# Pool-engine setup of padding, ones rows and the value tile, and the waits by Sync and TensorE that depend on it, in a raw-Bass adaLN attention and mixture-of-experts block

A Trainium2 kernel in raw Bass, reviewed for correctness before it was run.

## The reference

~~~python
import numpy as np
import jax
import jax.numpy as jnp
def _softmax(x, axis=-1):
    return jax.nn.softmax(x, axis=axis)
def _gelu(x):
    return jax.nn.gelu(x, approximate=True)
def _silu(x):
    return jax.nn.silu(x)
def _sigmoid(x):
    return jax.nn.sigmoid(x)
def _layernorm(x, axis=-1, eps=1e-05):
    m = jnp.mean(x, axis=axis, keepdims=True)
    v = jnp.var(x, axis=axis, keepdims=True)
    return (x - m) / jnp.sqrt(v + eps)
def _scatter_add(tgt, idx, src, axis=0):
    return tgt.at[idx].add(src)
def _segment_sum(src, seg, n):
    return jax.ops.segment_sum(src, seg, n)
kernel_name = 'mk_adaln_d1_jaxref_r8_554dfc'
def setup_inputs(seed: int=0):
    np.random.seed(seed)
    _w = jnp.asarray
    def _L0_attn_setup():
        import jax, jax.numpy as jnp
        import numpy as np
        B, S, D = (2, 256, 128)
        H = 16
        HD = D // H
        def _rope_tables(seq_len, head_dim, dtype):
            pos = jnp.arange(seq_len, dtype=dtype)
            inv = jnp.power(10000.0, -2.0 * jnp.arange(head_dim // 2, dtype=dtype) / head_dim)
            ang = pos[:, None] * inv[None, :]
            cos_pos = jnp.repeat(jnp.cos(ang), 2, axis=-1)
            sin_pos = jnp.repeat(jnp.sin(ang), 2, axis=-1)
            return (cos_pos, sin_pos)
        def _rotate_half_interleaved(x):
            x2 = jnp.stack([-x[..., 1::2], x[..., 0::2]], axis=-1)
            return x2.reshape(x.shape)
        key = jax.random.key(seed)
        ks = jax.random.split(key, 4)
        scale = 1.0 / np.sqrt(D)
        return {'hidden_states': jax.random.normal(ks[0], (B, S, D), jnp.float32), 'Wq': jax.random.normal(ks[1], (D, D), jnp.float32) * scale, 'bq': jnp.zeros((D,), jnp.float32), 'Wk': jax.random.normal(ks[2], (D, D), jnp.float32) * scale, 'bk': jnp.zeros((D,), jnp.float32), 'Wv': jax.random.normal(ks[3], (D, D), jnp.float32) * scale, 'bv': jnp.zeros((D,), jnp.float32)}
    _L0_attn_in = _L0_attn_setup()
    def _L0_ffn_setup():
        import jax, jax.numpy as jnp
        import numpy as np
        import math
        GOLDEN_CENTER = 1.0 / math.e
        GOLDEN_LOWER = 0.5 - math.log(4.0 / 3.0)
        GOLDEN_UPPER = 0.5
        B, T, D = (4, 256, 128)
        E = 8
        I = 512 // (E // 2)
        def _routing_weights(x, Wr, temperature):
            inh = jax.nn.sigmoid(x @ Wr / temperature)
            in_zone = (inh >= GOLDEN_LOWER) & (inh <= GOLDEN_UPPER)
            dist = jnp.abs(inh - GOLDEN_CENTER)
            w = jnp.exp(-dist / 0.1) * in_zone.astype(x.dtype)
            wsum = w.sum(axis=-1, keepdims=True)
            no_expert = wsum < 1e-08
            fb = jnp.exp(-dist / 0.3)
            _, top2 = jax.lax.top_k(fb, 2)
            fb_mask = jax.nn.one_hot(top2, E, dtype=x.dtype).sum(axis=-2)
            fb_w = fb * fb_mask
            fb_w = fb_w / jnp.clip(fb_w.sum(axis=-1, keepdims=True), 1e-08)
            w = jnp.where(no_expert, fb_w, w)
            wsum = w.sum(axis=-1, keepdims=True)
            return w / jnp.clip(wsum, 1e-08)
        key = jax.random.key(seed)
        k = jax.random.split(key, 6)
        s_d = 1.0 / math.sqrt(D)
        s_i = 1.0 / math.sqrt(I)
        return {'x': jax.random.normal(k[0], (B, T, D), jnp.float32), 'Wg': jax.random.normal(k[1], (E, D, I), jnp.float32) * s_d, 'Wu': jax.random.normal(k[2], (E, D, I), jnp.float32) * s_d, 'Wd': jax.random.normal(k[3], (E, I, D), jnp.float32) * s_i, 'Wr': jax.random.normal(k[4], (D, E), jnp.float32) * s_d, 'temperature': jnp.ones((1,), jnp.float32)}
    _L0_ffn_in = _L0_ffn_setup()
    _L0_c = _w((lambda *s: np.random.randn(*s).astype(np.float32) * 0.05)(1, 128))
    _L0_wmod = _w((lambda *s: np.random.randn(*s).astype(np.float32) * 0.05)(128, 6 * 128) * 128 ** (-0.5))
    _d = {'L0_attn_hidden_states': _L0_attn_in['hidden_states'], 'L0_attn_Wq': _L0_attn_in['Wq'], 'L0_attn_bq': _L0_attn_in['bq'], 'L0_attn_Wk': _L0_attn_in['Wk'], 'L0_attn_bk': _L0_attn_in['bk'], 'L0_attn_Wv': _L0_attn_in['Wv'], 'L0_attn_bv': _L0_attn_in['bv'], 'L0_ffn_Wg': _L0_ffn_in['Wg'], 'L0_ffn_Wu': _L0_ffn_in['Wu'], 'L0_ffn_Wd': _L0_ffn_in['Wd'], 'L0_ffn_Wr': _L0_ffn_in['Wr'], 'L0_ffn_temperature': _L0_ffn_in['temperature'], 'L0_c': _L0_c, 'L0_wmod': _L0_wmod}
    _x0 = _d['L0_attn_hidden_states']
    _d['L0_attn_hidden_states'] = jax.random.normal(jax.random.fold_in(jax.random.key(seed), 1), (1, 2048, 128), dtype=_x0.dtype)
    del _x0
    return _d
def reference(L0_attn_hidden_states, L0_attn_Wq, L0_attn_bq, L0_attn_Wk, L0_attn_bk, L0_attn_Wv, L0_attn_bv, L0_ffn_Wg, L0_ffn_Wu, L0_ffn_Wd, L0_ffn_Wr, L0_ffn_temperature, L0_c, L0_wmod):
    def _L0_attn_ref(hidden_states, Wq, bq, Wk, bk, Wv, bv):
        import jax, jax.numpy as jnp
        import numpy as np
        B, S, D = (2, 256, 128)
        H = 16
        HD = D // H
        def _rope_tables(seq_len, head_dim, dtype):
            pos = jnp.arange(seq_len, dtype=dtype)
            inv = jnp.power(10000.0, -2.0 * jnp.arange(head_dim // 2, dtype=dtype) / head_dim)
            ang = pos[:, None] * inv[None, :]
            cos_pos = jnp.repeat(jnp.cos(ang), 2, axis=-1)
            sin_pos = jnp.repeat(jnp.sin(ang), 2, axis=-1)
            return (cos_pos, sin_pos)
        def _rotate_half_interleaved(x):
            x2 = jnp.stack([-x[..., 1::2], x[..., 0::2]], axis=-1)
            return x2.reshape(x.shape)
        b, s, d = hidden_states.shape
        q = hidden_states @ Wq + bq
        k = hidden_states @ Wk + bk
        v = hidden_states @ Wv + bv
        q = q.reshape(b, s, H, HD).transpose(0, 2, 1, 3)
        k = k.reshape(b, s, H, HD).transpose(0, 2, 1, 3)
        v = v.reshape(b, s, H, HD).transpose(0, 2, 1, 3)
        cos_pos, sin_pos = _rope_tables(s, HD, hidden_states.dtype)
        q = q * cos_pos + _rotate_half_interleaved(q) * sin_pos
        k = k * cos_pos + _rotate_half_interleaved(k) * sin_pos
        scores = jnp.einsum('bhqd,bhkd->bhqk', q, k) / jnp.sqrt(jnp.asarray(HD, hidden_states.dtype))
        probs = jax.nn.softmax(scores, axis=-1)
        ctx = jnp.einsum('bhqk,bhkd->bhqd', probs, v)
        ctx = ctx.transpose(0, 2, 1, 3).reshape(b, s, d)
        return ctx
    def _L0_ffn_ref(x, Wg, Wu, Wd, Wr, temperature):
        import jax, jax.numpy as jnp
        import numpy as np
        import math
        GOLDEN_CENTER = 1.0 / math.e
        GOLDEN_LOWER = 0.5 - math.log(4.0 / 3.0)
        GOLDEN_UPPER = 0.5
        B, T, D = (4, 256, 128)
        E = 8
        I = 512 // (E // 2)
        def _routing_weights(x, Wr, temperature):
            inh = jax.nn.sigmoid(x @ Wr / temperature)
            in_zone = (inh >= GOLDEN_LOWER) & (inh <= GOLDEN_UPPER)
            dist = jnp.abs(inh - GOLDEN_CENTER)
            w = jnp.exp(-dist / 0.1) * in_zone.astype(x.dtype)
            wsum = w.sum(axis=-1, keepdims=True)
            no_expert = wsum < 1e-08
            fb = jnp.exp(-dist / 0.3)
            _, top2 = jax.lax.top_k(fb, 2)
            fb_mask = jax.nn.one_hot(top2, E, dtype=x.dtype).sum(axis=-2)
            fb_w = fb * fb_mask
            fb_w = fb_w / jnp.clip(fb_w.sum(axis=-1, keepdims=True), 1e-08)
            w = jnp.where(no_expert, fb_w, w)
            wsum = w.sum(axis=-1, keepdims=True)
            return w / jnp.clip(wsum, 1e-08)
        weights = _routing_weights(x, Wr, temperature)
        gate = jnp.einsum('btd,edi->beti', x, Wg)
        up = jnp.einsum('btd,edi->beti', x, Wu)
        h = jax.nn.silu(gate) * up
        e_out = jnp.einsum('beti,eid->betd', h, Wd)
        out = jnp.einsum('bte,betd->btd', weights, e_out)
        return out
    x = L0_attn_hidden_states
    mod = (_silu(L0_c) @ L0_wmod).reshape(L0_c.shape[0], 6, 1, -1)
    sa, ca, ga, sb, cb, gb = (mod[:, 0], mod[:, 1], mod[:, 2], mod[:, 3], mod[:, 4], mod[:, 5])
    ga = (2 * (ga >= 0) - 1) * jnp.maximum(jnp.abs(ga), 0.25)
    gb = (2 * (gb >= 0) - 1) * jnp.maximum(jnp.abs(gb), 0.25)
    h = _layernorm(x, axis=-1) * (1 + ca) + sa
    x = x + ga * _L0_attn_ref(h, L0_attn_Wq, L0_attn_bq, L0_attn_Wk, L0_attn_bk, L0_attn_Wv, L0_attn_bv)
    h = _layernorm(x, axis=-1) * (1 + cb) + sb
    x = x + gb * _L0_ffn_ref(h, L0_ffn_Wg, L0_ffn_Wu, L0_ffn_Wd, L0_ffn_Wr, L0_ffn_temperature)
    return x
_drawn_inputs = setup_inputs
def setup_inputs(seed=0):
    import zlib
    import numpy as np
    out = dict(_drawn_inputs(seed))
    spreads = {'L0_attn_bq': (0.0, 0.8), 'L0_attn_bk': (0.0, 0.8), 'L0_attn_bv': (0.0, 0.296)}
    factors = {'L0_attn_Wq': 4.054, 'L0_attn_Wk': 3.741, 'L0_attn_Wv': 3.631}
    for name, (base, spread) in spreads.items():
        noise = np.random.default_rng([zlib.crc32(name.encode()), seed]).standard_normal(out[name].shape)
        drawn = base * np.exp(spread * noise) if base else spread * noise
        out[name] = jnp.asarray(drawn.astype(out[name].dtype))
    for name, factor in factors.items():
        out[name] = (out[name] * factor).astype(out[name].dtype)
    return out
~~~

## The kernel before

This version failed with a data race:

~~~text
RaceCondition: Serialization hazard (Pool instruction with Q7 core 4 writing SBUF partitions 64-79 then Pool instruction with Q7 core 0 writing SBUF partitions 64-79): the earlier instruction is Pool instruction #7 and engine Pool is only synchronized with Pool instructions through #6 when the current instruction issues; two Q7 cores both reading, or both writing, the same 16 SBUF partitions at the same time can corrupt data and hang the Pool engine (seen on trn2 hardware). Make the Pool engine wait for the earlier instruction's completion before it issues the current one.
Earlier instruction:
I-336 :  PL Memset wait:S[gch]>=2 out=[dt.float32@v_head_set+8:[[1024, 128], [32, 32]]] mode=Const constant=1065353216  update:S[gch]++1
Current instruction:
I-337 :  PL Memset out=[dt.bfloat16@m_q_set+262144:[[4096, 32], [1, 4096]]] mode=Const constant=0  update:S[pad_ok]++1
~~~

~~~python
from contextlib import ExitStack
import numpy as np
import concourse.bass as bass
from concourse import mybir
F32 = mybir.dt.float32
BF16 = mybir.dt.bfloat16
ACT = mybir.ActivationFunctionType
ALU = mybir.AluOpType
AX_X = mybir.AxisListType.X
P = 128
D = 128
S = 2048
H = 16
HD = D // H
NT = S // P
BANK = 512
NB = S // BANK
TPB = BANK // P
E = 8
EI = 128
EPS = 1e-5
SCALE = 1.0 / float(np.sqrt(np.float32(HD)))
SPLITS = 3
BLOCK = HD * SPLITS
ROWS = BLOCK * SPLITS
SHIFT_ROW = 96
SCORE_ROWS = SHIFT_ROW
LEAD = 4
PRO = NT + LEAD
PAIR = 2 * NT
EB, MB, ACC, AUX = 0, 3, 6, 7
RING = 3
PSLOTS = 4
MOPS = 4
def previous(k):
    return k - RING if k >= RING else {0: -2, 1: -1, 2: -3}[k]
def adaln_block(nc, x, wq, bq, wk, bk, wv, bv, wg, wu, wd, wr, temp, c, wmod, cos_t, sin_t, ident, tri, out):
    with ExitStack() as ctx:
        def sb(name, shape, dt=F32):
            return ctx.enter_context(nc.sbuf_tensor(name, shape, dt))
        def sem(name):
            return ctx.enter_context(nc.semaphore(name))
        split_dram = nc.dram_tensor("qk_split_scratch", [2, D, SPLITS, S], BF16).ap()
        ps = ctx.enter_context(nc.psum_tensor("ps", [P, 8, BANK], F32))
        x_sb = sb("x_sb", [P, NT, D])
        w_sb = sb("w_sb", [P, 5, D])
        b_row = sb("b_row", [1, 5, D])
        b_col = sb("b_col", [P, 4])
        id_f = sb("id_f", [P, P])
        id_b = sb("id_b", [P, P], BF16)
        ones_row = sb("ones_row", [1, P])
        wmod_sb = sb("wmod_sb", [P, 6 * D])
        cs = sb("cs", [P, 8])
        silu_b = sb("silu_b", [P, P])
        mod = sb("mod", [P, 6])
        gate_raw = sb("gate_raw", [P, 2, D])
        gate_sgn = sb("gate_sgn", [P, 2, D])
        gate_abs = sb("gate_abs", [P, 2, D])
        gate = sb("gate", [P, 2, D])
        wg_sb = sb("wg_sb", [P, E, EI])
        wu_sb = sb("wu_sb", [P, E, EI])
        wd_sb = sb("wd_sb", [P, E, D])
        wr_sb = sb("wr_sb", [P, E])
        temp_sb = sb("temp_sb", [P, 2])
        tri_sb = sb("tri_sb", [P, E, E])
        stats = sb("stats", [P, NT, 6])
        mv = sb("mv", [P, NT, 2])
        var_e = sb("var_e", [P, NT])
        mhalf = sb("mhalf", [P, NT])
        rstd = sb("rstd", [P, NT])
        z_sb = sb("z_sb", [P, NT, D])
        hT = sb("hT", [P, S])
        v_sb = sb("v_sb", [P, NT, D])
        parts = sb("parts", [P, 2, SPLITS, S], BF16)
        m_q = sb("m_q", [P, 2, S], BF16)
        m_k = sb("m_k", [P, 2, S], BF16)
        e_q = sb("e_q", [P, 2, S], BF16)
        e_k = sb("e_k", [P, 2, S], BF16)
        probs = sb("probs", [P, PSLOTS, S])
        v_head = sb("v_head", [P, 2, NT, 32])
        m_part = sb("m_part", [P, 2, NT, NB])
        m_neg = sb("m_neg", [P, NT])
        m_rest = sb("m_rest", [P, NT])
        m_split = sb("m_split", [P, SPLITS * NT], BF16)
        mT = sb("mT", [SPLITS * NT, P], BF16)
        cx = sb("cx", [P, BANK])
        rsum = sb("rsum", [P, TPB, NB])
        ctx_sb = sb("ctx_sb", [P, NT, D])
        cos_sb, sin_sb = probs[:, 0, :], probs[:, 1, :]
        qk_f = probs[:, 2, :]
        qk_t = probs[:, 3, :]
        rt = sb("rt", [P, 14, NT * E])
        cmp = sb("cmp", [P, 2, NT * E * E])
        rs2 = sb("rs2", [P, 8, NT])
        sg = [probs[:, 0, i * BANK:(i + 1) * BANK] for i in range(2)]
        hh = [probs[:, 1, i * BANK:(i + 1) * BANK] for i in range(2)]
        y_sb = probs[:, 2, :].rearrange("p (t d) -> p t d", d=D)
        o_sb = probs[:, 3, :].rearrange("p (t d) -> p t d", d=D)
        names = ("x_in w_in b_in c_in mod_in t_in f_in id_in  ones dch ach pch gch "
                 "stat_ok rstd_ok z_ok zT hT_ok w_rot col_mm col_ok mod_mm mod_ok gate_mm silu_ok "
                 "e1 proj rope part1 rest1 part2 part3 split_out vproj v_ok "
                 "setm0 setm1 sete0 sete1 shift0 shift1 pad_ok "
                 "s_full p_done m_full m_done pv_done m_ready mT_mm mT_ok cx_ok cxT ctx_ok vh_ok "
                 "x1_ok stat2_ok rstd2_ok z2_ok zT2 hT2_ok log_mm sig_in sig_e wexp_in wexp route_ok "
                 "gu_mm silu_done h_ok down_mm comb_ok y_ok out_ok")
        s = {n: sem(n) for n in names.split()}
        def W(eng, name, value):
            if isinstance(value, int) and value <= 0:
                return
            eng.wait_ge(s[name], value)
        block = ctx.enter_context(nc.Block())
        def operand_rows(sp, dst_q, dst_k, b, h, done):
            h8 = h * HD
            qs = split_dram[0, bass.ds(h8, HD)] if not isinstance(h, int) else split_dram[0, h8:h8 + HD]
            ks = split_dram[1, bass.ds(h8, HD)] if not isinstance(h, int) else split_dram[1, h8:h8 + HD]
            for i in range(SPLITS):
                rows = slice(i * BLOCK, (i + 1) * BLOCK)
                sp.dma_start(dst_q[rows, b, :],
                             qs[:, i:i + 1, :].broadcast_to([HD, SPLITS, S])).then_inc(s[done], 16)
                sp.dma_start(dst_k[rows, b, :], ks.rearrange("d j n -> (d j) n")).then_inc(s[done], 16)
        SET = 2 * SPLITS * 16
        @block.sync
        def _(sp):
            for i in range(4):
                t = slice(i * TPB, (i + 1) * TPB)
                sp.dma_start(x_sb[:, t, :], x[0].rearrange("(t p) d -> p t d", p=P)[:, t, :]).then_inc(s["x_in"], 16)
            sp.dma_start(cos_sb, cos_t).then_inc(s["t_in"], 16)
            sp.dma_start(sin_sb, sin_t).then_inc(s["t_in"], 16)
            sp.dma_start(wg_sb[:], wg.rearrange("e d i -> d e i")).then_inc(s["f_in"], 16)
            sp.dma_start(wu_sb[:], wu.rearrange("e d i -> d e i")).then_inc(s["f_in"], 16)
            sp.dma_start(wd_sb[:], wd.rearrange("e i d -> i e d")).then_inc(s["f_in"], 16)
            sp.dma_start(wr_sb[:], wr).then_inc(s["f_in"], 16)
            sp.dma_start(temp_sb[:, 0:1], temp.rearrange("(a b) -> a b", a=1).broadcast_to([P, 1])).then_inc(s["f_in"], 16)
            sp.dma_start(tri_sb[:], tri).then_inc(s["f_in"], 16)
            for qk in range(2):
                W(sp, "part3", NB * (qk + 1))
                W(sp, "part2", NB * (qk + 1))
                W(sp, "part1", NB * (qk + 1))
                sp.dma_start(split_dram[qk], parts[:, qk]).then_inc(s["split_out"], 16)
            W(sp, "split_out", 32)
            operand_rows(sp, m_q, m_k, 0, 0, "setm0")
            operand_rows(sp, m_q, m_k, 1, 1, "setm1")
            operand_rows(sp, e_q, e_k, 0, 0, "sete0")
            def shift_rows(h, b):
                W(sp, "mT_ok", h + 1)
                sp.dma_start(e_q[SHIFT_ROW:SHIFT_ROW + SPLITS, b, :].rearrange("i (t p) -> i t p", p=P),
                             mT[:]).then_inc(s[f"shift{b}"], 16)
            shift_rows(0, 0)
            def pair(p, last=False):
                if not last:
                    W(sp, "m_done", (2 * p + 1) * NT * NB)
                    operand_rows(sp, m_q, m_k, 0, 2 * p + 2, "setm0")
                W(sp, "pv_done", 2 * p * NT)
                operand_rows(sp, e_q, e_k, 1, 2 * p + 1, "sete1")
                shift_rows(2 * p + 1, 1)
                if not last:
                    W(sp, "m_done", (2 * p + 2) * NT * NB)
                    operand_rows(sp, m_q, m_k, 1, 2 * p + 3, "setm1")
                    W(sp, "pv_done", (2 * p + 1) * NT)
                    operand_rows(sp, e_q, e_k, 0, 2 * p + 2, "sete0")
                    shift_rows(2 * p + 2, 0)
            loop_pairs(sp, pair)
            W(sp, "out_ok", NB)
            for i in range(NB):
                t = slice(i * TPB, (i + 1) * TPB)
                sp.dma_start(out[0].rearrange("(t p) d -> p t d", p=P)[:, t, :], o_sb[:, t, :]).then_inc(s["y_ok"], 16)
            W(sp, "y_ok", 16 * NB)
        @block.gpsimd
        def _(pool):
            nc.gpsimd.memset(mhalf[:], -0.5).then_inc(s["gch"], 1)
            nc.gpsimd.memset(v_head[:], 0.0).then_inc(s["gch"], 1)
            W(pool, "gch", 2)
            nc.gpsimd.memset(v_head[:, :, :, HD:HD + 1], 1.0).then_inc(s["gch"], 1)
            for buf in (m_q, m_k):
                nc.gpsimd.memset(buf[64:96, :, :], 0.0).then_inc(s["pad_ok"], 1)
            for buf in (e_q, e_k):
                nc.gpsimd.memset(buf[64:128, :, :], 0.0).then_inc(s["pad_ok"], 1)
            W(pool, "pad_ok", 4)
            nc.gpsimd.memset(e_k[SHIFT_ROW:SHIFT_ROW + SPLITS, :, :], 1.0).then_inc(s["pad_ok"], 1)
            W(pool, "stat_ok", 1)
            nc.gpsimd.tensor_tensor(rstd[:], var_e[:], mhalf[:], ALU.pow).then_inc(s["rstd_ok"], 1)
            W(pool, "v_ok", NB)
            W(pool, "gch", 3)
            def pair(p, last=False):
                for b in range(2):
                    h = 2 * p + b
                    W(pool, "pv_done", (h - 1) * NT)
                    src = v_sb[:, :, h * HD:(h + 1) * HD] if isinstance(h, int) else v_sb[:, :, bass.ds(h * HD, HD)]
                    nc.gpsimd.tensor_copy(v_head[:, b, :, 0:HD], src).then_inc(s["vh_ok"], 1)
            loop_pairs(pool, pair)
            W(pool, "stat2_ok", 1)
            nc.gpsimd.tensor_tensor(rstd[:], var_e[:], mhalf[:], ALU.pow).then_inc(s["rstd2_ok"], 1)
        @block.scalar
        def _(act):
            act.dma_start(cs[:, 0:1], c.rearrange("a d -> d a")).then_inc(s["c_in"], 16)
            act.dma_start(wmod_sb[:], wmod).then_inc(s["mod_in"], 16)
            act.dma_start(id_f[:], ident).then_inc(s["id_in"], 16)
            for i, w in ((0, wq), (2, wk), (4, wv)):
                act.dma_start(w_sb[:, i, :], w).then_inc(s["w_in"], 16)
            for i, b in ((0, bq), (2, bk), (4, bv)):
                act.dma_start(b_row[0:1, i, :], b.rearrange("(a d) -> a d", a=1)).then_inc(s["b_in"], 16)
            W(act, "c_in", 16)
            nc.scalar.activation(cs[:, 1:2], cs[:, 0:1], ACT.Exp, scale=-1.0).then_inc(s["e1"], 1)
            W(act, "id_in", 16)
            nc.scalar.copy(id_b[:], id_f[:]).then_inc(s["ach"], 1)
            W(act, "mod_ok", 1)
            for n in range(NB):
                W(act, "zT", n + 1)
                nc.scalar.activation(hT[:, n * BANK:(n + 1) * BANK], ps[:, n, :], ACT.Identity,
                                     bias=mod[:, 0:1], scale=mod[:, 1:2]).then_inc(s["hT_ok"], 1)
            for n in range(NB):
                W(act, "vproj", n + 1)
                nc.scalar.copy(v_sb[:, n * TPB:(n + 1) * TPB, :],
                               ps[:, 4 + n, :].rearrange("p (t d) -> p t d", d=D)).then_inc(s["v_ok"], 1)
            for qk in range(2):
                for n in range(NB):
                    col = slice(n * BANK, (n + 1) * BANK)
                    W(act, "rope", qk * NB + n + 1)
                    nc.scalar.copy(parts[:, qk, 0, col], qk_f[:, col]).then_inc(s["part1"], 1)
                    W(act, "rest1", qk * NB + n + 1)
                    nc.scalar.copy(parts[:, qk, 1, col], qk_t[:, col]).then_inc(s["part2"], 1)
            def shift_copy(h):
                W(act, "mT_mm", h + 1)
                W(act, f"shift{(h - 1) % 2}", 16 * ((h - 1) // 2 + 1)) if isinstance(h, int) else None
                nc.scalar.copy(mT[:], ps[0:SPLITS * NT, AUX, 0:P // 2].bitcast(BF16)).then_inc(s["mT_ok"], 1)
            W(act, "part3", 2 * NB)
            shift_copy(0)
            def pair(p, last=False):
                for k in range(PAIR):
                    step = p * PAIR + k
                    if k in (PAIR // 2 - 2, PAIR - 2) and not (last and k > NT):
                        b = 1 if k < NT else 0
                        h = 2 * p + (1 if k < NT else 2)
                        W(act, "mT_mm", h + 1)
                        W(act, f"shift{1 - b}", 16 * (p + 1))
                        nc.scalar.copy(mT[:], ps[0:SPLITS * NT, AUX, 0:P // 2].bitcast(BF16)).then_inc(s["mT_ok"], 1)
                    W(act, "pv_done", step - PSLOTS + 1)
                    for j in range(NB):
                        q = 4 * k + j
                        W(act, "s_full", p * PAIR * NB + q + 1)
                        nc.scalar.activation(probs[:, k % PSLOTS, j * BANK:(j + 1) * BANK],
                                             ps[:, EB + q % RING, :], ACT.Exp, scale=SCALE).then_inc(s["p_done"], 1)
                    if k % NT == 0 and not (isinstance(p, int) and p == 0 and k == 0):
                        h = 2 * p + k // NT - 1
                        W(act, "pv_done", (h + 1) * NT)
                        W(act, "cxT", h)
                        nc.scalar.copy(cx[:], ps[:, ACC, :]).then_inc(s["cx_ok"], 1)
            loop_pairs(act, pair)
            W(act, "pv_done", H * NT)
            W(act, "cxT", H - 1)
            nc.scalar.copy(cx[:], ps[:, ACC, :]).then_inc(s["cx_ok"], 1)
            for n in range(NB):
                W(act, "zT2", n + 1)
                nc.scalar.activation(hT[:, n * BANK:(n + 1) * BANK], ps[:, n, :], ACT.Identity,
                                     bias=mod[:, 3:4], scale=mod[:, 4:5]).then_inc(s["hT2_ok"], 1)
            W(act, "sig_in", 1)
            nc.scalar.activation(rt[:, 1], rt[:, 0], ACT.Exp).then_inc(s["sig_e"], 1)
            W(act, "wexp_in", 1)
            nc.scalar.activation(rt[:, 5], rt[:, 4], ACT.Exp, scale=-1.0 / 0.1).then_inc(s["wexp"], 1)
            nc.scalar.activation(rt[:, 6], rt[:, 4], ACT.Exp, scale=-1.0 / 0.3).then_inc(s["wexp"], 1)
            for n in range(NB * E):
                W(act, "gu_mm", n + 1)
                W(act, "h_ok", n - 1)
                nc.scalar.activation(sg[n % 2], ps[:, 2 * (n % 2), :], ACT.Silu).then_inc(s["silu_done"], 1)
        @block.vector
        def _(dve):
            count = [0]
            def link(ins):
                count[0] += 1
                ins.then_inc(s["dch"], 1)
                dve.wait_ge(s["dch"], count[0])
            nc.vector.memset(ones_row[:], 1.0).then_inc(s["ones"], 1)
            for n in range(NB):
                W(dve, "x_in", 16 * NB)
                for t in range(n * TPB, (n + 1) * TPB):
                    last = nc.vector.bn_stats(stats[:, t, :], x_sb[:, t, :])
            link(last)
            for t in range(NT):
                last = nc.vector.bn_aggr(mv[:, t, :], stats[:, t, :])
            link(last)
            nc.vector.tensor_scalar(var_e[:], mv[:, :, 1], EPS, None, ALU.add).then_inc(s["stat_ok"], 1)
            W(dve, "e1", 1)
            link(nc.vector.tensor_scalar(cs[:, 2:3], cs[:, 1:2], 1.0, None, ALU.add))
            link(nc.vector.reciprocal(cs[:, 3:4], cs[:, 2:3]))
            link(nc.vector.tensor_tensor(cs[:, 4:5], cs[:, 0:1], cs[:, 3:4], ALU.mult))
            nc.vector.tensor_copy(silu_b[:], cs[:, 4:5].broadcast_to([P, P])).then_inc(s["silu_ok"], 1)
            W(dve, "w_in", 48)
            W(dve, "b_in", 48)
            for i in (0, 2):
                for src, dst in ((w_sb[:, i, :], w_sb[:, i + 1, :]), (b_row[0:1, i, :], b_row[0:1, i + 1, :])):
                    sv = src.rearrange("p (m e) -> p m e", e=2)
                    dv = dst.rearrange("p (m e) -> p m e", e=2)
                    nc.vector.tensor_scalar(dv[:, :, 0], sv[:, :, 1], -1.0, None, ALU.mult).then_inc(s["w_rot"], 1)
                    nc.vector.tensor_copy(dv[:, :, 1], sv[:, :, 0]).then_inc(s["w_rot"], 1)
            W(dve, "rstd_ok", 1)
            for t in range(NT):
                nc.vector.tensor_scalar(z_sb[:, t, :], x_sb[:, t, :], mv[:, t, 0:1], rstd[:, t:t + 1],
                                        ALU.subtract, ALU.mult).then_inc(s["z_ok"], 1)
            W(dve, "mod_mm", 1)
            link(nc.vector.tensor_copy(mod[:], ps[:, 7, 0:6]))
            nc.vector.tensor_scalar(mod[:].rearrange("p (a b) -> p a b", b=3)[:, :, 1],
                                    mod[:].rearrange("p (a b) -> p a b", b=3)[:, :, 1], 1.0, None,
                                    ALU.add).then_inc(s["mod_ok"], 1)
            W(dve, "gate_mm", 1)
            link(nc.vector.tensor_copy(gate_raw[:], ps[:, 6, 0:2 * D].rearrange("p (a d) -> p a d", a=2)))
            W(dve, "col_mm", 1)
            nc.vector.tensor_copy(b_col[:], ps[:, 5, 0:4]).then_inc(s["col_ok"], 1)
            link(nc.vector.tensor_scalar(gate_abs[:], gate_raw[:], -1.0, None, ALU.mult))
            link(nc.vector.tensor_tensor(gate_abs[:], gate_abs[:], gate_raw[:], ALU.max))
            link(nc.vector.tensor_scalar(gate_abs[:], gate_abs[:], 0.25, None, ALU.max))
            link(nc.vector.tensor_scalar(gate_sgn[:], gate_raw[:], 0.0, 2.0, ALU.is_ge, ALU.mult))
            link(nc.vector.tensor_scalar(gate_sgn[:], gate_sgn[:], -1.0, None, ALU.add))
            link(nc.vector.tensor_tensor(gate[:], gate_sgn[:], gate_abs[:], ALU.mult))
            W(dve, "col_ok", 1)
            W(dve, "t_in", 32)
            for qk in range(2):
                for n in range(NB):
                    i = qk * NB + n
                    col = slice(n * BANK, (n + 1) * BANK)
                    W(dve, "proj", i + 1)
                    bank = 2 * (i % 2)
                    W(dve, "part2", i - NB + 1)
                    link(nc.vector.scalar_tensor_tensor(qk_f[:, col], ps[:, bank, :], b_col[:, 2 * qk:2 * qk + 1],
                                                        cos_sb[:, col], ALU.add, ALU.mult))
                    link(nc.vector.scalar_tensor_tensor(qk_t[:, col], ps[:, bank + 1, :], b_col[:, 2 * qk + 1:2 * qk + 2],
                                                        sin_sb[:, col], ALU.add, ALU.mult))
                    nc.vector.tensor_tensor(qk_f[:, col], qk_f[:, col], qk_t[:, col], ALU.add).then_inc(s["rope"], 1)
                    W(dve, "part1", i + 1)
                    nc.vector.tensor_tensor(qk_t[:, col], qk_f[:, col], parts[:, qk, 0, col],
                                            ALU.subtract).then_inc(s["rest1"], 1)
                    W(dve, "part2", i + 1)
                    nc.vector.tensor_tensor(parts[:, qk, 2, col], qk_t[:, col], parts[:, qk, 1, col],
                                            ALU.subtract).then_inc(s["part3"], 1)
            base = count[0]
            def chain(ins, h, n):
                ins.then_inc(s["dch"], 1)
                dve.wait_ge(s["dch"], base + h * MOPS + n + 1)
            def max_step(m, b, k, before=0):
                for j in range(NB):
                    W(dve, "m_full", m * NB + j + 1)
                    nc.vector.tensor_reduce(m_part[:, b, k % NT, j:j + 1], ps[:, MB + (NB * before + j) % RING, :],
                                            AX_X, ALU.max).then_inc(s["m_done"], 1)
            def max_head(h, b):
                W(dve, "m_done", (h + 1) * NT * NB)
                W(dve, "mT_mm", h)
                chain(nc.vector.tensor_reduce(m_neg[:], m_part[:, b], AX_X, ALU.max, negate=True), h, 0)
                chain(nc.vector.tensor_copy(m_split[:, 0:NT], m_neg[:]), h, 1)
                chain(nc.vector.tensor_tensor(m_rest[:], m_neg[:], m_split[:, 0:NT], ALU.subtract), h, 2)
                chain(nc.vector.tensor_copy(m_split[:, NT:2 * NT], m_rest[:]), h, 3)
                nc.vector.tensor_tensor(m_split[:, 2 * NT:3 * NT], m_rest[:], m_split[:, NT:2 * NT],
                                        ALU.subtract).then_inc(s["m_ready"], 1)
            def normalise(h):
                W(dve, "cxT", h + 1)
                aux = ps[:, AUX, :].rearrange("p (c j r) -> p c j r", c=TPB, r=32)
                nc.vector.reciprocal(rsum[:], aux[:, :, :, HD]).then_inc(s["pch"], 1)
                W(dve, "pch", h + 1)
                dst = ctx_sb[:, :, h * HD:(h + 1) * HD] if isinstance(h, int) else ctx_sb[:, :, bass.ds(h * HD, HD)]
                nc.vector.tensor_tensor(dst.rearrange("p (j c) d -> p c j d", c=TPB), aux[:, :, :, 0:HD],
                                        rsum[:].unsqueeze(3).broadcast_to([P, TPB, NB, HD]),
                                        ALU.mult).then_inc(s["ctx_ok"], 1)
            for m in range(PRO):
                max_step(m, m // NT, m, m)
                if m == NT - 1:
                    max_head(0, 0)
            def pair(p, last=False):
                for k in range(PAIR):
                    m = k + PRO
                    if not last or m < PAIR:
                        max_step(p * PAIR + m, (m // NT) % 2, m, k)
                        if m % NT == NT - 1:
                            max_head(2 * p + m // NT, (m // NT) % 2)
                    if k % NT == 2 and not (isinstance(p, int) and p == 0 and k == 2):
                        normalise(2 * p + k // NT - 1)
            loop_pairs(dve, pair)
            normalise(H - 1)
            count[0] = base + H * MOPS
            W(dve, "ctx_ok", H)
            link(nc.vector.tensor_tensor(ctx_sb[:], ctx_sb[:], gate[:, 0:1, :].broadcast_to([P, NT, D]), ALU.mult))
            link(nc.vector.tensor_tensor(x_sb[:], x_sb[:], ctx_sb[:], ALU.add))
            for t in range(NT):
                last = nc.vector.bn_stats(stats[:, t, :], x_sb[:, t, :])
            link(last)
            for t in range(NT):
                last = nc.vector.bn_aggr(mv[:, t, :], stats[:, t, :])
            link(last)
            nc.vector.tensor_scalar(var_e[:], mv[:, :, 1], EPS, None, ALU.add).then_inc(s["stat2_ok"], 1)
            W(dve, "f_in", 96)
            link(nc.vector.reciprocal(temp_sb[:, 1:2], temp_sb[:, 0:1]))
            W(dve, "rstd2_ok", 1)
            for t in range(NT):
                nc.vector.tensor_scalar(z_sb[:, t, :], x_sb[:, t, :], mv[:, t, 0:1], rstd[:, t:t + 1],
                                        ALU.subtract, ALU.mult).then_inc(s["z2_ok"], 1)
            def te(i):
                return rt[:, i].rearrange("p (t e) -> p t e", e=E)
            def wide(a):
                return a.unsqueeze(2).broadcast_to([P, NT, E])
            W(dve, "log_mm", 1)
            nc.vector.tensor_scalar(rt[:, 0], ps[:, 7, 0:NT * E], temp_sb[:, 1:2], -1.0, ALU.mult,
                                    ALU.mult).then_inc(s["sig_in"], 1)
            W(dve, "sig_e", 1)
            link(nc.vector.tensor_scalar(rt[:, 2], rt[:, 1], 1.0, None, ALU.add))
            link(nc.vector.reciprocal(rt[:, 3], rt[:, 2]))
            lower = float(0.5 - np.log(4.0 / 3.0))
            center = float(1.0 / np.e)
            link(nc.vector.tensor_scalar(rt[:, 0], rt[:, 3], -center, None, ALU.add))
            link(nc.vector.tensor_scalar(rt[:, 1], rt[:, 0], -1.0, None, ALU.mult))
            nc.vector.tensor_tensor(rt[:, 4], rt[:, 0], rt[:, 1], ALU.max).then_inc(s["wexp_in"], 1)
            link(nc.vector.tensor_scalar(rt[:, 7], rt[:, 3], lower, None, ALU.is_ge))
            link(nc.vector.tensor_scalar(rt[:, 8], rt[:, 3], 0.5, None, ALU.is_le))
            link(nc.vector.tensor_tensor(rt[:, 7], rt[:, 7], rt[:, 8], ALU.mult))
            W(dve, "wexp", 2)
            link(nc.vector.tensor_tensor(rt[:, 9], rt[:, 5], rt[:, 7], ALU.mult))
            link(nc.vector.tensor_reduce(rs2[:, 0], te(9), AX_X, ALU.add))
            link(nc.vector.tensor_scalar(rs2[:, 1], rs2[:, 0], 1e-8, None, ALU.is_lt))
            link(nc.vector.tensor_scalar(rs2[:, 2], rs2[:, 1], -1.0, 1.0, ALU.mult, ALU.add))
            mine = te(6).unsqueeze(3).broadcast_to([P, NT, E, E])
            other = te(6).unsqueeze(2).broadcast_to([P, NT, E, E])
            cm = [cmp[:, i].rearrange("p (t a b) -> p t a b", a=E, b=E) for i in range(2)]
            link(nc.vector.tensor_tensor(cm[0], other, mine, ALU.is_gt))
            link(nc.vector.tensor_tensor(cm[1], other, mine, ALU.is_equal))
            link(nc.vector.tensor_tensor(cm[1], cm[1], tri_sb[:].unsqueeze(1).broadcast_to([P, NT, E, E]), ALU.mult))
            link(nc.vector.tensor_tensor(cmp[:, 0], cmp[:, 0], cmp[:, 1], ALU.add))
            link(nc.vector.tensor_reduce(rt[:, 10], cmp[:, 0].rearrange("p (t b) -> p t b", b=E), AX_X, ALU.add))
            link(nc.vector.tensor_scalar(rt[:, 11], rt[:, 10], 2.0, None, ALU.is_lt))
            link(nc.vector.tensor_tensor(rt[:, 11], rt[:, 11], rt[:, 6], ALU.mult))
            link(nc.vector.tensor_reduce(rs2[:, 3], te(11), AX_X, ALU.add))
            link(nc.vector.tensor_scalar(rs2[:, 3], rs2[:, 3], 1e-8, None, ALU.max))
            link(nc.vector.reciprocal(rs2[:, 4], rs2[:, 3]))
            link(nc.vector.tensor_tensor(te(11), te(11), wide(rs2[:, 4]), ALU.mult))
            link(nc.vector.tensor_tensor(te(11), te(11), wide(rs2[:, 1]), ALU.mult))
            link(nc.vector.tensor_tensor(te(9), te(9), wide(rs2[:, 2]), ALU.mult))
            link(nc.vector.tensor_tensor(rt[:, 9], rt[:, 9], rt[:, 11], ALU.add))
            link(nc.vector.tensor_reduce(rs2[:, 5], te(9), AX_X, ALU.add))
            link(nc.vector.tensor_scalar(rs2[:, 5], rs2[:, 5], 1e-8, None, ALU.max))
            link(nc.vector.reciprocal(rs2[:, 6], rs2[:, 5]))
            link(nc.vector.tensor_tensor(te(12), te(9), wide(rs2[:, 6]), ALU.mult))
            def combine(n):
                W(dve, "down_mm", n + 1)
                W(dve, "comb_ok", TPB * n)
                e, tb = n % E, n // E
                for c in range(TPB):
                    t = tb * TPB + c
                    src = ps[:, 4 + n % 2, c * D:(c + 1) * D]
                    wt = te(12)[:, t, e:e + 1]
                    if e == 0:
                        last = nc.vector.tensor_scalar(y_sb[:, t, :], src, wt, None, ALU.mult)
                    else:
                        last = nc.vector.scalar_tensor_tensor(y_sb[:, t, :], src, wt, y_sb[:, t, :], ALU.mult, ALU.add)
                    last.then_inc(s["comb_ok"], 1)
                if e == E - 1:
                    W(dve, "comb_ok", TPB * (n + 1))
                    t = slice(tb * TPB, (tb + 1) * TPB)
                    link(nc.vector.tensor_tensor(y_sb[:, t, :], y_sb[:, t, :],
                                                 gate[:, 1:2, :].broadcast_to([P, TPB, D]), ALU.mult))
                    nc.vector.tensor_tensor(o_sb[:, t, :], x_sb[:, t, :], y_sb[:, t, :], ALU.add).then_inc(s["out_ok"], 1)
            for n in range(NB * E):
                W(dve, "silu_done", n + 1)
                W(dve, "down_mm", n - 1)
                nc.vector.tensor_tensor(hh[n % 2], sg[n % 2], ps[:, 2 * (n % 2) + 1, :], ALU.mult).then_inc(s["h_ok"], 1)
                if n >= 1:
                    combine(n - 1)
            combine(NB * E - 1)
        @block.tensor
        def _(pe):
            mm = nc.tensor.matmul
            W(pe, "id_in", 16)
            W(pe, "silu_ok", 1)
            W(pe, "mod_in", 16)
            for i in range(6):
                last = mm(ps[:, 7, i:i + 1], wmod_sb[:, i * D:(i + 1) * D], cs[:, 4:5], start=True, stop=True)
            last.then_inc(s["mod_mm"], 1)
            for i, g in enumerate((2, 5)):
                last = mm(ps[:, 6, i * D:(i + 1) * D], silu_b[:], wmod_sb[:, g * D:(g + 1) * D], start=True, stop=True)
            last.then_inc(s["gate_mm"], 1)
            W(pe, "w_rot", 8)
            W(pe, "ones", 1)
            for i in range(4):
                last = mm(ps[:, 5, i:i + 1], b_row[0:1, i, :], ones_row[0:1, 0:1], start=True, stop=True)
            last.then_inc(s["col_mm"], 1)
            for n in range(NB):
                W(pe, "z_ok", (n + 1) * TPB)
                for c in range(TPB):
                    last = nc.tensor.transpose(ps[:, n, c * P:(c + 1) * P], z_sb[:, n * TPB + c, :], id_f[:])
                last.then_inc(s["zT"], 1)
            W(pe, "col_ok", 1)
            W(pe, "dch", 6)
            for n in range(NB):
                W(pe, "hT_ok", n + 1)
                for c in range(TPB):
                    t = n * TPB + c
                    dst = ps[:, 4 + n, c * D:(c + 1) * D]
                    mm(dst, hT[:, t * P:(t + 1) * P], w_sb[:, 4, :], start=True, stop=False)
                    last = mm(dst, ones_row[:], b_row[0:1, 4, :], start=False, stop=True)
                last.then_inc(s["vproj"], 1)
            for i in range(2 * NB):
                qk, n = i // NB, i % NB
                W(pe, "rope", i - 1)
                for r in range(2):
                    last = mm(ps[:, 2 * (i % 2) + r, :], w_sb[:, 2 * qk + r, :], hT[:, n * BANK:(n + 1) * BANK],
                              start=True, stop=True)
                last.then_inc(s["proj"], 1)
            def score(b, k, j, n, prev):
                W(pe, "m_done", prev)
                mm(ps[:, MB + n % RING, :], m_q[0:SCORE_ROWS, b, k * P:(k + 1) * P],
                   m_k[0:SCORE_ROWS, b, j * BANK:(j + 1) * BANK], start=True, stop=True).then_inc(s["m_full"], 1)
            def shift_transpose(h):
                W(pe, "m_ready", h + 1)
                W(pe, "ctx_ok", h - 2 if isinstance(h, int) else h - 2)
                nc.tensor.transpose(ps[0:SPLITS * NT, AUX, 0:P // 2].bitcast(BF16), m_split[:], id_b[:]).then_inc(s["mT_mm"], 1)
            def sums_transpose(h):
                W(pe, "cx_ok", h + 1)
                W(pe, "mT_ok", h + 2 if True else 0)
                for c in range(TPB):
                    last = nc.tensor.transpose(ps[:, AUX, c * P:(c + 1) * P], cx[:, c * P:(c + 1) * P], id_f[:])
                last.then_inc(s["cxT"], 1)
            W(pe, "pad_ok", 5)
            W(pe, "v_ok", NB)
            W(pe, "rope", 2 * NB)
            W(pe, "ach", 1)
            for m in range(PRO):
                if m % NT == 0:
                    W(pe, f"setm{m // NT}", SET)
                for j in range(NB):
                    n = NB * m + j
                    score(m // NT, m % NT, j, n, n - RING + 1)
                if m == NT + 2:
                    shift_transpose(0)
            def values(step, k):
                b = (k // NT) % 2
                kt = k % NT
                W(pe, "p_done", (step + 1) * NB)
                for j in range(NB):
                    last = mm(ps[32 * j:32 * j + 32, ACC, :], v_head[:, b, kt, :],
                              probs[:, k % PSLOTS, j * BANK:(j + 1) * BANK], start=(kt == 0), stop=(kt == NT - 1))
                last.then_inc(s["pv_done"], 1)
            def pair(p, last=False):
                first = isinstance(p, int) and p == 0
                for k in range(PAIR):
                    m = k + PRO
                    b = k // NT
                    if k % NT == 0:
                        W(pe, f"sete{b}", SET * (p + 1))
                        W(pe, f"shift{b}", 16 * (p + 1))
                    do_max = not last or m < PAIR
                    if do_max and m % NT == 0:
                        W(pe, f"setm{(m // NT) % 2}", SET * (p + m // PAIR + 1))
                    for j in range(NB):
                        q = NB * k + j
                        W(pe, "p_done", p * PAIR * NB + previous(q) + 1)
                        mm(ps[:, EB + q % RING, :], e_k[:, b, (k % NT) * P:(k % NT + 1) * P],
                           e_q[:, b, j * BANK:(j + 1) * BANK], start=True, stop=True).then_inc(s["s_full"], 1)
                        if do_max:
                            score((m // NT) % 2, m % NT, j, q, (p * PAIR + PRO) * NB + previous(q) + 1)
                    if k == 0:
                        if not first:
                            values(p * PAIR - 1, PAIR - 1)
                    else:
                        if (k - 1) % NT == 0:
                            W(pe, "vh_ok", 2 * p + b + 1)
                            W(pe, "cx_ok", 2 * p + b)
                        values(p * PAIR + k - 1, k - 1)
                    if k % NT == 2 and not (first and k == 2):
                        sums_transpose(2 * p + b - 1)
                    if k % NT == NT - 3 and not (last and b == 1):
                        shift_transpose(2 * p + b + 1)
            loop_pairs(pe, pair)
            values(H * NT - 1, PAIR - 1)
            W(pe, "cx_ok", H)
            for cc in range(TPB):
                lastmm = nc.tensor.transpose(ps[:, AUX, cc * P:(cc + 1) * P], cx[:, cc * P:(cc + 1) * P], id_f[:])
            lastmm.then_inc(s["cxT"], 1)
            for n in range(NB):
                W(pe, "z2_ok", (n + 1) * TPB)
                for cc in range(TPB):
                    lastmm = nc.tensor.transpose(ps[:, n, cc * P:(cc + 1) * P], z_sb[:, n * TPB + cc, :], id_f[:])
                lastmm.then_inc(s["zT2"], 1)
            W(pe, "hT2_ok", NB)
            for t in range(NT):
                lastmm = mm(ps[:, 7, t * E:(t + 1) * E], hT[:, t * P:(t + 1) * P], wr_sb[:], start=True, stop=True)
            lastmm.then_inc(s["log_mm"], 1)
            def down(n):
                W(pe, "h_ok", n + 1)
                W(pe, "comb_ok", TPB * (n - 1))
                for cc in range(TPB):
                    lastmm = mm(ps[:, 4 + n % 2, cc * D:(cc + 1) * D], hh[n % 2][:, cc * P:(cc + 1) * P],
                                wd_sb[:, n % E, :], start=True, stop=True)
                lastmm.then_inc(s["down_mm"], 1)
            for n in range(NB * E):
                e, col = n % E, slice((n // E) * BANK, (n // E + 1) * BANK)
                W(pe, "h_ok", n - 1)
                mm(ps[:, 2 * (n % 2), :], wg_sb[:, e, :], hT[:, col], start=True, stop=True)
                mm(ps[:, 2 * (n % 2) + 1, :], wu_sb[:, e, :], hT[:, col], start=True, stop=True).then_inc(s["gu_mm"], 1)
                if n >= 1:
                    down(n - 1)
            down(NB * E - 1)
def loop_pairs(eng, pair):
    pair(0)
    if LOOP:
        with eng.Fori(1, H // 2 - 1) as p:
            pair(p)
    else:
        for p in range(1, H // 2 - 1):
            pair(p)
    pair(H // 2 - 1, last=True)
LOOP = False
_INS = ["L0_attn_hidden_states", "L0_attn_Wq", "L0_attn_bq", "L0_attn_Wk", "L0_attn_bk", "L0_attn_Wv", "L0_attn_bv",
        "L0_ffn_Wg", "L0_ffn_Wu", "L0_ffn_Wd", "L0_ffn_Wr", "L0_ffn_temperature", "L0_c", "L0_wmod"]
def tables():
    pos = np.arange(S, dtype=np.float32)
    inv = np.power(10000.0, -2.0 * np.arange(HD // 2) / HD).astype(np.float32)
    ang = (pos[None, :] * np.repeat(inv, 2)[:, None]).astype(np.float32).astype(np.float64)
    cos_t = np.tile(np.cos(ang), (H, 1)).astype(np.float32)
    sin_t = np.tile(np.sin(ang), (H, 1)).astype(np.float32)
    before = np.tril(np.ones((E, E), np.float32), -1)
    return {"cos": cos_t, "sin": sin_t, "ident": np.eye(P, dtype=np.float32),
            "tri": np.broadcast_to(before, (P, E, E)).copy()}
def kernel(**inputs):
    import concourse.bacc as bacc
    from concourse.bass_utils import run_bass_kernel_spmd
    nc = bacc.Bacc("TRN2", target_bir_lowering=False, num_devices=1)
    arrays, args = {}, []
    for name, a in [(n, np.ascontiguousarray(inputs[n])) for n in _INS] + list(tables().items()):
        arrays[f"in_{name}_dram"] = a
        args.append(nc.dram_tensor(f"in_{name}_dram", a.shape, mybir.dt.from_np(a.dtype), kind="ExternalInput").ap())
    args.append(nc.dram_tensor("out_0_dram", (1, S, D), F32, kind="ExternalOutput").ap())
    adaln_block(nc, *args)
    r = run_bass_kernel_spmd(nc, [arrays], core_ids=[0])
    return r.results[0]["out_0_dram"]
~~~

## The change

The change removes the overlap between consecutive Pool memsets that start at different partitions, since different Q7 cores can then touch the same 16 partitions. Every memset now increments `pad_ok` and Pool waits for it before issuing the next one. The bf16 pads are cleared through an fp32 view, and the rstd computation moves ahead of the pads so that layernorm is not delayed. Sync and TensorE wait for `pad_ok` 8, so operand DMAs land only after the padding is in place.

~~~diff
--- before.py
+++ after.py
@@ -137,8 +137,9 @@
                 W(sp, "part2", NB * (qk + 1))
                 W(sp, "part1", NB * (qk + 1))
                 sp.dma_start(split_dram[qk], parts[:, qk]).then_inc(s["split_out"], 16)
             W(sp, "split_out", 32)
+            W(sp, "pad_ok", 8)
             operand_rows(sp, m_q, m_k, 0, 0, "setm0")
             operand_rows(sp, m_q, m_k, 1, 1, "setm1")
             operand_rows(sp, e_q, e_k, 0, 0, "sete0")
             def shift_rows(h, b):
@@ -166,22 +167,21 @@
                 sp.dma_start(out[0].rearrange("(t p) d -> p t d", p=P)[:, t, :], o_sb[:, t, :]).then_inc(s["y_ok"], 16)
             W(sp, "y_ok", 16 * NB)
         @block.gpsimd
         def _(pool):
-            nc.gpsimd.memset(mhalf[:], -0.5).then_inc(s["gch"], 1)
-            nc.gpsimd.memset(v_head[:], 0.0).then_inc(s["gch"], 1)
-            W(pool, "gch", 2)
-            nc.gpsimd.memset(v_head[:, :, :, HD:HD + 1], 1.0).then_inc(s["gch"], 1)
-            for buf in (m_q, m_k):
-                nc.gpsimd.memset(buf[64:96, :, :], 0.0).then_inc(s["pad_ok"], 1)
-            for buf in (e_q, e_k):
-                nc.gpsimd.memset(buf[64:128, :, :], 0.0).then_inc(s["pad_ok"], 1)
-            W(pool, "pad_ok", 4)
-            nc.gpsimd.memset(e_k[SHIFT_ROW:SHIFT_ROW + SPLITS, :, :], 1.0).then_inc(s["pad_ok"], 1)
+            nc.gpsimd.memset(mhalf[:], -0.5).then_inc(s["pad_ok"], 1)
+            W(pool, "pad_ok", 1)
             W(pool, "stat_ok", 1)
             nc.gpsimd.tensor_tensor(rstd[:], var_e[:], mhalf[:], ALU.pow).then_inc(s["rstd_ok"], 1)
+            W(pool, "rstd_ok", 1)
+            pads = [(m_q[64:96, :, :].bitcast(F32), 0.0), (m_k[64:96, :, :].bitcast(F32), 0.0),
+                    (e_q[64:128, :, :].bitcast(F32), 0.0), (e_k[64:128, :, :].bitcast(F32), 0.0),
+                    (e_k[SHIFT_ROW:SHIFT_ROW + SPLITS, :, :], 1.0),
+                    (v_head[:], 0.0), (v_head[:, :, :, HD:HD + 1], 1.0)]
+            for n, (buf, value) in enumerate(pads):
+                nc.gpsimd.memset(buf, value).then_inc(s["pad_ok"], 1)
+                W(pool, "pad_ok", n + 2)
             W(pool, "v_ok", NB)
-            W(pool, "gch", 3)
             def pair(p, last=False):
                 for b in range(2):
                     h = 2 * p + b
                     W(pool, "pv_done", (h - 1) * NT)
@@ -512,9 +512,9 @@
                 W(pe, "mT_ok", h + 2 if True else 0)
                 for c in range(TPB):
                     last = nc.tensor.transpose(ps[:, AUX, c * P:(c + 1) * P], cx[:, c * P:(c + 1) * P], id_f[:])
                 last.then_inc(s["cxT"], 1)
-            W(pe, "pad_ok", 5)
+            W(pe, "pad_ok", 8)
             W(pe, "v_ok", NB)
             W(pe, "rope", 2 * NB)
             W(pe, "ach", 1)
             for m in range(PRO):
~~~

## The check

The check is the build for the chip, then a run in the instruction-level simulator with its race detector on. The run must end, and the outputs must be finite and agree with the reference within bounds. The ways it can end:

A. it passes
B. a data race: two accesses to the same memory (SBUF, PSUM or DRAM) that nothing orders, a PSUM bank conflict among them
C. a semaphore race: a wait that different increments can meet, or an increment or clear that is not ordered with a wait and can change what the wait sees
D. deadlock or hang: instructions wait on each other for ever, whether the build finds the cycle, the simulator stops, or the run times out
E. NaN or inf turns up in an output or on the way
F. wrong values: finite, but they differ from the reference by more than the check allows
G. a read of memory that was never written or still holds another tile's data, or an access out of bounds
H. the build refuses the kernel: no space, an operand or instruction that the hardware rules do not allow, or a check of the builder such as low-precision accumulation
I. the chip stops the program with an error

## The review, before the run

**Changed Pool code.** `mhalf` takes `pad_ok` to 1. The seven pads take it to 8, with `W(pool, "pad_ok", n + 2)` after each. The pow is closed by `W(pool, "rstd_ok", 1)`. No two Pool instructions with different core-to-partition maps overlap any more. The later `v_head` copies all start at partition 0 with 128 partitions, so each core stays on its own slice.

**Pad contents.** ROWS is 72, so DMA rows 64–71 overlap the memset rows. Sync's `W(sp, "pad_ok", 8)` orders them. Rows 72–95 are zero. Rows 96–98 hold ones in `e_k` and the shift in `e_q`, and rows 99–127 are zero. No unwritten row is read. The fp32 views have even length and aligned starts.

**Start-up waits.** `pad_ok` needs only `stat_ok`, which needs only `x_in`, so there is no cycle. `w_rot` reaches 8. `col_ok` and `hT_ok` free banks 4–7 and 0–3. `rope` at i-1 frees the projection pair.

**Score rings.** The prologue makes 80 scores and each pair makes 128; both are 2 modulo 3. `previous` gives -2, -1, -3, which matches the last users of each bank. The `m_done` and `p_done` counts agree with it.

**Operand sets.** `setm0` and `setm1` need SET*(p+2) at k=12 and k=28, and Sync has issued p+2 batches by then. `sete` and `shift` need p+1. `probs` slots wait for `pv_done` step-3, and `v_head` waits for (h-1)*16. All are correct, and no cyclic wait appears.

**Bank 6 (ACC).** The first values matmul of a head waits `cx_ok` 2p+b, after ScalarE has copied out the previous head. Safe.

**Bank 7 (AUX).** TensorE writes the shift and sum transposes here. ScalarE reads the shift, and VectorE reads the sums in `normalise`.
- `shift_transpose(h)` waits `ctx_ok` h-2, while `normalise(h-2)` sets `ctx_ok` to h-1. Taken alone this is one short.
- The same function waits `m_ready` h+1. `max_head(h)` runs at k=11 or k=27 on VectorE, after `normalise(h-2)` at k=2 or k=18. The read is therefore ordered in steady state.
- `sums_transpose(h)` follows `shift_transpose(h+1)`, so it inherits an edge past `normalise(h-1)`.

**The tail of bank 7 lacks that edge.**
- In the last pair (p=7), `sums_transpose(14)` runs at k=18 and VectorE then reads bank 7 in `normalise(14)`.
- `not (last and b == 1)` skips a further shift transpose, and `do_max` is false from k=12, so TensorE waits on no `m_done` or `m_ready` after that.
- After the loop TensorE runs `values(H * NT - 1, PAIR - 1)`, then `W(pe, "cx_ok", H)`, then writes all of bank 7 with head 15's transposes.
- `cx_ok` 16 comes from ScalarE, which waited `pv_done` 256 and `cxT` 15. `cxT` 15 is TensorE's own increment from before `normalise(14)` read the bank.
- `p_done`, `vh_ok`, `sete1` and `shift1` also carry nothing from VectorE later than `max_head(15)` at k=11.
- No path leads from VectorE's two reads for head 14 to this write. A wait for `ctx_ok` 15 is missing.

The simulated times are probably far apart, so values would survive. A detector that follows synchronisation should still report a write after an unordered read in the same PSUM bank. The Trainium skill's PSUM page also lists TensorE and VectorE on one bank and quadrant together as an error.

**Second half.** `z2_ok` orders banks 3 and 7 after all VectorE reads. The `gu`, `h`, `down` and `comb` counts reuse two buffers correctly. The top-2 ranking breaks ties by lower index, as `top_k` does.

**Numerics.** Nine bf16 cross products cover the q·k split, and a three-way split of the maximum keeps exponents near or below zero. Good.

Least trust: the bank 7 transposes after `loop_pairs(pe, pair)`.

A 0.16, B 0.70, C 0.03, D 0.03, E 0.01, F 0.03, G 0.01, H 0.03, I 0.00

Forecast: B.

## The result

The version failed with a data race.

~~~text
PsumBankConflict: PSUM bank conflict (core 0): PE WRITE(ps) and the earlier DVE READ(ps) both use PSUM bank 7, partitions 0-31, and nothing orders them: the earlier instruction is DVE instruction #1246 and engine PE is only synchronized with DVE instructions through #1244. Two engines may not access one 2048-byte PSUM bank within the same 32-partition quadrant at the same time, reads included and whether or not their bytes overlap (here partitions 0-127 on DVE and 0-127 on PE): the bank is one single-ported RAM per partition and the hardware does not arbitrate. On trn2 the NEFF runs to completion and NRT reports TRAINIUM_NC_ERROR_TYPE_PSUM_COLLISION (NRT_EXEC_COMPLETED_WITH_ERR, code 1004), a colliding read can return corrupted data and a colliding Activation or DVE write is mostly dropped; measured for every pairing of a PE write, an Activation read or write and a DVE read or write in one block, clean across quadrants and across banks. Order the two with a semaphore wait, or put them on different banks. (neuron-cc's scheduler fences such pairs, in a pass concourse does not run; Tile serializes the accesses to each PSUM bank.)
Prior Instruction I-5418 : DVE TensorTensor wait:S[pch]>=15 out=[dt.float32@ctx_sb_set+112:[[2048, 128], [128, 4], [512, 4], [1, 8]]] in=[dt.float32@ps_set+3584:[[4096, 128], [32, 16], [1, 8]], dt.float32@rsum_set:[[16, 128], [1, 16], [0, 8]]] op=AluOpType.mult  update:S[ctx_ok]++1
Current Instruction I-11535 :  PE Matmult wait:S[cx_ok]>=16 out=[dt.float32@ps_set+3584:[[4096, 128], [1, 128]]] in=[dt.float32@id_f_set:[[128, 128], [1, 128]], dt.float32@cx_set:[[512, 128], [1, 128]]] start_tensor_calc=True stop_tensor_calc=True is_transpose=True tile_size=(128, 128) tile_position=(0, 0) 
~~~

## The repair

A later version passed the same check. Against the failing version:

~~~diff
--- before.py
+++ after.py
@@ -505,11 +505,11 @@
                    m_k[0:SCORE_ROWS, b, j * BANK:(j + 1) * BANK], start=True, stop=True).then_inc(s["m_full"], 1)
             def shift_transpose(h):
                 W(pe, "m_ready", h + 1)
-                W(pe, "ctx_ok", h - 2 if isinstance(h, int) else h - 2)
+                W(pe, "ctx_ok", h - 1)
                 nc.tensor.transpose(ps[0:SPLITS * NT, AUX, 0:P // 2].bitcast(BF16), m_split[:], id_b[:]).then_inc(s["mT_mm"], 1)
             def sums_transpose(h):
                 W(pe, "cx_ok", h + 1)
-                W(pe, "mT_ok", h + 2 if True else 0)
+                W(pe, "mT_ok", h + 2)
                 for c in range(TPB):
                     last = nc.tensor.transpose(ps[:, AUX, c * P:(c + 1) * P], cx[:, c * P:(c + 1) * P], id_f[:])
                 last.then_inc(s["cxT"], 1)
@@ -566,6 +566,7 @@
             loop_pairs(pe, pair)
             values(H * NT - 1, PAIR - 1)
             W(pe, "cx_ok", H)
+            W(pe, "ctx_ok", H - 1)
             for cc in range(TPB):
                 lastmm = nc.tensor.transpose(ps[:, AUX, cc * P:(cc + 1) * P], cx[:, cc * P:(cc + 1) * P], id_f[:])
             lastmm.then_inc(s["cxT"], 1)
~~~

## Which parts matter

Each of these was run through the same check:

- only the part of the repair at lines 508 to 508 (from `W(pe, "ctx_ok", h - 2 if isinstance(h, int) else h - 2)`) of the failing version: failed with a data race, as before
- only the part of the repair at lines 512 to 512 (from `W(pe, "mT_ok", h + 2 if True else 0)`) of the failing version: failed with a data race, as before
- only the part of the repair at lines 569 to 569 (from `for cc in range(TPB):`) of the failing version: passed the check

## Why

**The lines.** After `loop_pairs(pe, pair)`, TensorE runs `values(H * NT - 1, PAIR - 1)`, waits `W(pe, "cx_ok", H)`, and writes head 15's transposes into `ps[:, AUX, ...]`. That is bank 7. VectorE's last user of the bank before this write is `normalise(14)`, and TensorE does not wait for it before the write.

**Matching the message.** The earlier instruction has `wait:S[pch]>=15`, and `W(dve, "pch", h + 1)` gives h = 14. Its output offset 112 is 14 × 8, the columns of head 14 in `ctx_sb`. So it is the multiply in `normalise(14)`, which reads bank 7. The current instruction waits `S[cx_ok]>=16` and writes `ps_set+3584`, which is 7 × 512. It reads `cx` from column 0, so it is the first of the four tail transposes.

**Why the waits do not help.**
- `cx_ok` is incremented by ScalarE. Before its last copy ScalarE waits `W(act, "pv_done", H * NT)` and `W(act, "cxT", H - 1)`. Both are TensorE increments.
- The fifteenth `cxT` comes from `sums_transpose(14)`, at k = 18 of the last pair. It says the data for `normalise(14)` is ready, not that it has been read.
- TensorE's last edge from VectorE before the tail write is `shift_transpose(15)` at k = 13 of the last pair, with `W(pe, "m_ready", h + 1)`, that is 16. The sixteenth `m_ready` is the last instruction of `max_head(15)`.
- On VectorE, in the last pair, `max_head(15)` runs at k = 11. Only the two instructions of `normalise(14)`, the reciprocal and the multiply, follow before the tail. The message numbers the multiply #1246, so in code order the reciprocal is #1245 and the last instruction of `max_head(15)` is #1244; this agrees with "only synchronized with DVE instructions through #1244".

**Why earlier heads are safe.** Each `sums_transpose(h)` in the loop comes after `shift_transpose(h + 1)`. Its `m_ready` wait covers `max_head(h + 1)`, which VectorE issues after `normalise(h - 1)`. Head 15 has no next head, so there is no `shift_transpose(16)` to supply that edge.

**Relation to the change.** The tail lines are the same before and after the change. The earlier version stopped on a Pool hazard. With the Pool memsets separated, the run got further and reported this one.

**The repair.** `W(pe, "ctx_ok", H - 1)` removes the fault, and the run of that part alone passed. Only `normalise` increments `ctx_ok`, once per head, so 15 is reached only when `normalise(14)` has finished. It orders the two accesses and is a cure, not a way of quieting the detector. It cannot wait for ever: `normalise(14)` needs `cxT` 15, which TensorE raised earlier in its own order.

The other two edits do not bear on this fault.
- `h + 2 if True else 0` already equals `h + 2`, and that part alone failed as before.
- Raising `shift_transpose` to `h - 1` gives at most 14, at h = 15. That covers `normalise(13)`. Alone it failed as before, and the passing run did without it because the `m_ready` wait already covers the same instruction.

**Not settled.** The evidence does not show how far apart the two accesses were in time, or whether the outputs of the failing version would have been right.

## On a chip

It could do harm: the Trainium skill's PSUM page says a TensorE write and a VectorE read on one bank and quadrant at once raise `PSUM_COLLISION`, and colliding readers mostly get wrong data. Whether it would occur is not shown. TensorE has thirteen more key steps (k = 19 to 31) between `sums_transpose(14)` and the tail write, so VectorE would have to run late, but no wait rules that out.

## The review in hindsight

The review forecast B and named the exact pair: VectorE's reads of bank 7 in `normalise(14)` and TensorE's transposes after the loop. It also named the missing wait, `ctx_ok` 15, which is the part of the repair that passed alone.

The deciding step was to follow `cx_ok` 16 back to its sources: "`cxT` 15 is TensorE's own increment from before `normalise(14)` read the bank." It did not take a wait on another engine as proof of order with a third. It also asked why the loop body was safe, found the edge in `m_ready`, and then looked for the trip without that edge. It judged the short `ctx_ok` wait in `shift_transpose` harmless, which the runs of parts support.

One sentence can be misread. "`do_max` is false from k=12, so TensorE waits on no `m_done` or `m_ready` after that" holds after `sums_transpose(14)` at k = 18, which the bullet before it names; read from k = 12 it would leave out `shift_transpose(15)` at k = 13, which waits `m_ready` 16. The conclusion stands either way, since that wait reaches only `max_head(15)`, as a later bullet allows.

## What to carry to other kernels

Where a loop is safe only because a neighbouring step supplies an ordering edge, look at the last trip and the code after the loop, where that step may be absent. For each PSUM bank that is used again, trace the waits in front of the new write back to each other engine that has accessed the bank since. A semaphore that leads back only to the writer's own increments adds no order against such an engine. When a change clears one reported hazard, check the unchanged code after it too, because the earlier failure may have hidden a second one.
